# A change to a kernel

A Trainium2 kernel in raw Bass. Each change is traced through the code before it is run; then its result is given, and at the end why.

## The inputs

From the reference program:

~~~python
kernel_name = 'mk_gnn_resnorm_d4_gnn_r64_590b6a'
~~~

The reference program's inputs, by name, type and shape:

~~~text
x: float32 [50000, 256]
src: int32 [25000]
dst: int32 [25000]
edge_type_16: int32 [25000]
edge_type_24: int32 [25000]
edge_weight: float32 [25000]
L0_gnn_W: float32 [256, 512]
L0_gnn_gamma: float32 [256]
L0_gnn_beta: float32 [256]
L1_gnn_W1: float32 [16, 64, 4, 4]
L1_gnn_root1: float32 [256, 256]
L1_gnn_bias1: float32 [256]
L1_gnn_W2: float32 [16, 64, 4, 4]
L1_gnn_root2: float32 [256, 256]
L1_gnn_bias2: float32 [256]
L2_gnn_relation_emb: float32 [24, 256]
L2_gnn_fc_w: float32 [256, 512]
L2_gnn_fc_b: float32 [256]
L3_gnn_W1: float32 [256, 256]
L3_gnn_b1: float32 [256]
L3_gnn_W2: float32 [256, 256]
L3_gnn_b2: float32 [256]
~~~

## The kernel

This version passes the check below. Parts that the changes do not touch are left out, as marked.

~~~python
from contextlib import ExitStack
import numpy as np
import concourse.bass as bass
from concourse import mybir
F32 = mybir.dt.float32
BF16 = mybir.dt.bfloat16
F16 = mybir.dt.float16
I32 = mybir.dt.int32
ALU = mybir.AluOpType
ACT = mybir.ActivationFunctionType
AX = mybir.AxisListType
P = 128
N_NODES, D, N_EDGES = 50000, 256, 25000
TILES = -(-N_NODES // P)
ROWS = TILES * P
RING = 8
HOP, OCT = 16, 8
# ... lines 18 to 21 left out
ITEM_CHUNKS = -(-(MAX_ITEMS + 3 * RING) // P)
ITEMS = ITEM_CHUNKS * P
R1, R2 = 16, 24
ROW = D + 2 * R2
GROUP = 32
CHUNK_RING = 8
CHUNK_SLOTS = 24
CHUNKS = -(-(N_EDGES // P + R1) // CHUNK_SLOTS) * CHUNK_SLOTS
# ... lines 30 to 33 left out
OTHER, NODE, KIND, WEIGHT, MESSAGE = range(5)
# ... lines 35 to 38 left out
        self.meta = sb(f"{name}_meta", [P, ITEMS, FIELDS], F32)
# ... lines 40 to 52 left out
        self.index = sb("rel_index", [P, CHUNKS], I32)
# ... lines 54 to 66 left out
    def sb(self, name, shape, dt):
        return self.ctx.enter_context(self.nc.sbuf_tensor(f"{self.name}_{name}", shape, dt))
# ... lines 69 to 80 left out
def move_tiles(sp, graph, s, tiles, source, result, target, later=(), lead=0):
# ... lines 82 to 87 left out
    def load(stream, row, slot, used=None):
        buffer, origin, loaded, done, _ = stream
# ... lines 90 to 121 left out
        sp.sem_inc(s["passed"], 1)
        for stream in streams:
            sp.wait_ge(stream[2][slot], (groups + 1 + (stream[4] - slot + RING - 1) // RING) * 16)
            sp.sem_inc(s["passed"], 1)
def gather_rows(pool, graph, s, index, gathered, source, extra=0, field=OTHER, count=N_NODES):
    limit = pool.alloc_register(f"limit_{s['name']}")
# ... lines 128 to 136 left out
        both = slice(slot, slot + 2)
# ... lines 138 to 140 left out
        pool.sem_inc(s["passed"], 1)
# ... lines 142 to 152 left out
            pool.sem_inc(s["passed"], 1)
# ... lines 154 to 156 left out
        pool.sem_inc(s["passed"], 1)
# ... lines 158 to 160 left out
        pool.sem_inc(s["passed"], 1)
def ring_sems(ph, x_done, g_done="g_done", residual=False):
    s = {k: ph.sem(k) for k in ("zeroed", "out_ready", "passed", "g_zeroed", "index_copied")}
    s["in_x"] = [ph.sem(f"in_x{k}") for k in range(RING)]
    s["in_g"] = [ph.pool_dma_sem(f"in_g{k}") for k in range(PAIRS)]
    s["stored"] = [ph.sem(f"stored{k}") for k in range(RING)]
    if residual:
        s["in_res"] = [ph.sem(f"in_res{k}") for k in range(RING)]
# ... lines 169 to 174 left out
    def step(self, instruction):
        self.count += 1
        instruction.then_inc(self.sem, 1)
        self.eng.wait_ge(self.sem, self.count)
# ... lines 179 to 182 left out
        self.item_id = sb("item_id", [P, ITEM_CHUNKS], F32)
# ... lines 184 to 187 left out
        self.ones = sb("ones", [P, P], F32)
        self.ones_b = sb("ones_b", [P, P], BF16)
        self.zeros_b = sb("zeros_b", [P, P], BF16)
        self.ident = sb("ident", [P, P], F32)
        self.ident_b = sb("ident_b", [P, P], BF16)
        self.before = sb("before", [P, P], BF16)
# ... lines 194 to 196 left out
        made, numbered, spared = ph.sem("made"), ph.sem("numbered"), ph.sem("spared")
# ... lines 198 to 259 left out
        s_hot, s_hist, s_start = ph.sem("hot"), ph.sem("hist"), ph.sem("start")
# ... lines 261 to 345 left out
                    chain.step(dve.tensor_tensor(b["base"][:], b["end"][:], b["count"][:], ALU.subtract))
# ... lines 347 to 444 left out
def make_items(nc, c, graphs, item_records, item_rows):
    with Phase(nc, "items") as ph:
# ... lines 447 to 449 left out
        base = ph.sb("base", [P, ITEM_CHUNKS], F32)
# ... lines 451 to 457 left out
        with nc.Block() as block:
            @block.vector
            def _(dve):
                chain = Chain(dve, s_v)
                for o in range(2):
                    b = graphs[o].buckets
                    n = TILES
                    for q in range(ITEM_CHUNKS):
# ... lines 466 to 468 left out
                        for what, out in (("base", base), ("end", end)):
                            chain.step(dve.scalar_tensor_tensor(junk[:, 0:n], c.iota[:, 0:n], tile_id[:, o, q:q + 1],
                                                                b[what][:, 0:n], ALU.is_equal, ALU.mult,
                                                                accum_out=out[:, q:q + 1]))
# ... lines 473 to 505 left out
def pass_wait(eng, s, sem, value):
    eng.wait_ge(sem, value)
    eng.sem_inc(s["passed"], 1)
def one_hot(dve, c, graph, out, item, weight, sem):
    dve.tensor_scalar(out, c.iota[:, 0:P], graph.meta[:, bass.ds(item, 1), NODE],
                      weight, ALU.is_equal, ALU.mult).then_inc(sem, 1)
class Pair:
    def __init__(self, group, n):
        self.number = group * PAIRS + n
        self.item = group * RING + 2 * n
        self.slot = 2 * n % RING
        self.lap = group + n // PAIRS
        self.both = slice(self.slot, self.slot + 2)
    def each(self):
        return [(self.item + q, self.slot + q) for q in range(2)]
    def wait(self, eng, sem):
        eng.wait_ge(sem, self.number + 1)
# ... lines 523 to 525 left out
    for _ in range(n):
        pe.matmul(spare, c.ones_b[:], c.zero_row[:], start=True, stop=True)
def run_pairs(eng, graph, steps):
    groups = load_groups(eng, graph)
    for n in range(-max(ahead for _, ahead in steps), 0):
        for step, ahead in steps:
            if n + ahead >= 0:
                step(Pair(0, n + ahead))
    with eng.Fori(0, groups) as g:
        for n in range(PAIRS):
            for step, ahead in steps:
                step(Pair(g, n + ahead))
class Norm:
# ... lines 539 to 545 stand in the diff
        self.eps = eps
    def centre(self, dve, pair):
        dve.tensor_scalar(self.minus_mean[:, pair.both], self.sum[:, pair.both], -1.0 / D, None, ALU.mult)\
# ... lines 549 to 555 stand in the diff
        self.square(act, pair, values)
        pair.wait_items(act, self.squared)
        act.activation(self.sd[:, pair.both], self.squares[:, pair.both], ACT.Sqrt, scale=1.0 / D, bias=self.eps[:])\
# ... lines 559 to 562 left out
    def shift(self, dve, pair):
# ... lines 564 to 566 left out
    def apply(self, act, s, pair, result, values, scale=None, done=None):
        pass_wait(act, s, self.shifted, pair.number + 1)
        for _, k in pair.each():
            act.wait_ge(s["stored"][k], (pair.lap + 1) * 16)
            act.activation(result[:, k, 0:D], values[:, k, :], ACT.Identity,
                           scale=(self.scale if scale is None else scale)[:, k:k + 1], bias=self.bias[:, k:k + 1])\
                .then_inc(s["out_ready"] if done is None else done, 1)
def mean_layer(nc, c, graph, w, gamma, beta, eps, x_in, x_out):
    with Phase(nc, "l0") as ph:
        x, gathered, agg_t, x_t, products, scaled, shifted, summed, result = (
            ph.sb(k, [P, RING, D], F32) for k in ("x", "gathered", "agg_t", "x_t", "products", "scaled", "shifted",
                                                  "summed", "result"))
        index = ph.sb("index", [P, RING, 1], I32)
        hot = ph.sb("hot", [P, RING, P], F32)
# ... lines 581 to 637 left out
                def evacuate(pair):
                    for j, k in pair.each():
                        act.wait_ge(s["turned"], j + 1)
                        act.copy(x_t[:, k, :], ps_x[k % 2]).then_inc(s["xt"], 1)
# ... lines 642 to 675 left out
def count_edges(nc, c, graphs, all_node_rows, relations, rel_source):
    HALF = RING // 2
    graph, node_rows = graphs[1], all_node_rows[1]
    with Phase(nc, "count") as ph:
        hot = ph.sb("hot", [P, RING, P], BF16)
# ... lines 681 to 684 left out
        row = ph.sb("row", [P, 2, RING, P], F16)
        hot_t = ph.sb("hot_t", [P, 2, RING, P], F32)
# ... lines 687 to 690 left out
        ps_e = [ph.ps(f"e{h}", [P, 2 * D])[:, 0:RING * R1] for h in range(2)]
        s = {k: ph.sem(k) for k in ("made", "counted", "taken", "zeroed", "passed", "turned", "named", "named_out",
                                    "summed", "hot_t", "kind2", "looked", "own", "shared", "chain", "last")}
# ... lines 694 to 698 left out
        LISTS = 20
# ... lines 700 to 735 left out
                    sp.sem_inc(s["passed"], 1)
# ... lines 737 to 760 left out
                dve.sem_inc(s["passed"], 1)
# ... lines 762 to 767 left out
                    dve.sem_inc(s["passed"], 1)
                    dve.tensor_scalar(hot_t[:, h], row[:, h], c.item_id[:, 0:1], None, ALU.is_equal).then_inc(s["hot_t"], 1)
# ... lines 770 to 832 left out
def message_phase(nc, c, relations, name, blocks, x_in, messages):
    with Phase(nc, name) as ph:
        R = CHUNK_RING
        wide = ph.sb("wide", [P, 2, R1, P], F32)
        gathered, message = ph.sb("gathered", [P, CHUNK_SLOTS, D], F32), ph.sb("message", [P, R, D], F32)
        x_t = ph.sb("x_t", [P, R, D], F32)
        ps_x = [ph.ps(f"x{k}", [P, 2, D]) for k in range(2)]
        ps_m = [ph.ps(f"m{k}", [P, 2, D]) for k in range(2)]
# ... lines 841 to 844 left out
        s_passed = ph.sem("passed")
# ... lines 846 to 933 left out
def relation_layer(nc, c, graph, name, root, bias, eps, x_in, messages, x_out, residual=None, project=None):
    with Phase(nc, name) as ph:
        x, gathered, x_t, total, biased = (
            ph.sb(k, [P, RING, D], F32) for k in ("x", "gathered", "x_t", "total", "biased"))
        result = ph.sb("result", [P, RING, D if project is None else ROW], F32)
        res, summed = (None, None) if residual is None else (ph.sb(k, [P, RING, D], F32) for k in ("res", "summed"))
        index = ph.sb("index", [P, RING, 1], I32)
        hot = ph.sb("hot", [P, RING, P], F32)
# ... lines 942 to 954 left out
        norm = Norm(ph, "norm", eps) if residual is not None else None
# ... lines 956 to 969 left out
                def add_up(pair, q):
                    j, k = pair.each()[q]
                    if q == 0:
                        pass_wait(dve, s, s["b_done"], pair.item + 2)
                    dve.wait_ge(s["total"], j + 1)
                    dve.scalar_tensor_tensor(total[:, k, :], total[:, (k - 1) % RING, :],
                                             graph.keep[:, bass.ds(j, 1)], ps_b[k // 2 % 2][:, k % 2, :],
                                             ALU.mult, ALU.add).then_inc(s["total"], 1)
# ... lines 978 to 1005 left out
                    dve.sem_inc(s["out_ready"], s["ready_from"])
# ... lines 1007 to 1015 left out
                def evacuate(pair):
                    pair.wait_items(act, s["turned"])
                    for j, k in pair.each():
                        act.activation(x_t[:, k, :], ps_x[k // 2 % 2][:, k % 2, :], ACT.Copy,
                                       scale=graph.first[:, bass.ds(j, 1)]).then_inc(s["xt"], 1)
# ... lines 1021 to 1079 left out
        x, gathered, agg_t, x_t, mix_t, biased, leaky, summed, result = (
            ph.sb(k, [P, RING, D], F32) for k in ("x", "gathered", "agg_t", "x_t", "mix_t", "biased", "leaky", "summed",
                                                  "result"))
        index = ph.sb("index", [P, RING, 1], I32)
        hot = ph.sb("hot", [P, RING, P], F32)
        squares = ph.sb("squares", [P, 2, D], F32)
        square_sum, length, guarded, inverse = (ph.sb(k, [P, RING], F32) for k in ("square_sum", "length", "guarded",
                                                                                   "inverse"))
# ... lines 1088 to 1094 left out
        norm = Norm(ph, "norm", eps)
# ... lines 1096 to 1137 left out
                def add(pair):
                    pair.wait(dve, s["inverted"])
                    for j, k in pair.each():
                        dve.scalar_tensor_tensor(summed[:, k, :], leaky[:, k, :], inverse[:, k:k + 1], x[:, k, :],
                                                 ALU.mult, ALU.add, accum_out=norm.sum[:, k:k + 1]).then_inc(s["summed"], 1)
# ... lines 1143 to 1155 left out
                def evacuate(pair):
                    for j, k in pair.each():
                        act.wait_ge(s["turned"], j + 1)
                        act.copy(x_t[:, k, :], ps_x[k % 2]).then_inc(s["xt"], 1)
                def measure(pair):
                    for j, k in pair.each():
                        act.wait_ge(s["leaky"], j + 1)
                        act.activation(squares[:, k % 2, :], leaky[:, k, :], ACT.Square, accum_out=square_sum[:, k:k + 1])\
                            .then_inc(s["squared"], 1)
                    pair.wait_items(act, s["squared"])
                    act.activation(length[:, pair.both], square_sum[:, pair.both], ACT.Sqrt).then_inc(s["rooted"], 1)
# ... lines 1167 to 1196 left out
MASK = -1e30
FLOOR = -1e29
TINY = 1e-24
LN_SCALE = 16
class InverseRoot:
    def __init__(self, ph, name):
        self.v, self.log, self.y, self.a, self.b, self.root = (
            ph.sb(f"{name}_{k}", [P, HOP], F32) for k in ("v", "log", "y", "a", "b", "root"))
        self.have_v, self.logged, self.first, self.s_a, self.s_b, self.done = (
            ph.sem(f"{name}_{k}") for k in ("have_v", "logged", "first", "s_a", "s_b", "done"))
    def guess(self, act, shift, pair):
        pair.wait(act, self.have_v)
        act.activation(self.log[:, pair.both], self.v[:, pair.both], ACT.Ln, scale=float(2 ** LN_SCALE)).then_inc(self.logged, 1)
        pair.wait(act, self.logged)
        act.activation(self.y[:, pair.both], self.log[:, pair.both], ACT.Exp, scale=-0.5, bias=shift[:])\
            .then_inc(self.first, 1)
    def square(self, dve, pair):
        pair.wait(dve, self.first)
        dve.tensor_tensor(self.a[:, pair.both], self.y[:, pair.both], self.y[:, pair.both], ALU.mult).then_inc(self.s_a, 1)
    def weigh(self, dve, pair):
        pair.wait(dve, self.s_a)
        dve.scalar_tensor_tensor(self.b[:, pair.both], self.a[:, pair.both], -0.5, self.v[:, pair.both], ALU.mult, ALU.mult)\
            .then_inc(self.s_b, 1)
    def improve(self, dve, pair):
        pair.wait(dve, self.s_b)
        dve.scalar_tensor_tensor(self.root[:, pair.both], self.b[:, pair.both], 1.5, self.y[:, pair.both], ALU.add, ALU.mult)\
            .then_inc(self.done, 1)
class Octet:
    def __init__(self, group, n):
        self.number = group * 2 + n
        self.item = group * HOP + OCT * n
        self.base = OCT * (n % 2)
        self.half = n % 2
        self.lap = group + n // 2
        self.both = slice(self.base, self.base + OCT)
        self.dynamic = not isinstance(self.number, int)
    def each(self):
        return [(self.item + q, self.base + q) for q in range(OCT)]
    def after(self, n):
        return self.dynamic or self.number >= n
    def wait(self, eng, sem):
        eng.wait_ge(sem, self.number + 1)
    def wait_items(self, eng, sem):
        eng.wait_ge(sem, self.item + OCT)
def load_hops(eng, graph):
    return (load_groups(eng, graph) + 1) // 2
def run_octets(eng, graph, steps):
    hops = load_hops(eng, graph)
    for n in range(-max(ahead for _, ahead in steps), 0):
        for step, ahead in steps:
            if n + ahead >= 0:
                step(Octet(0, n + ahead))
    with eng.Fori(0, hops) as g:
# ... lines 1250 to 1255 stand in the diff
    with Phase(nc, name) as ph:
        x = ph.sb("x", [P, HOP, ROW], F32)
        gathered = ph.sb("gathered", [P, HOP, ROW], F32)
        index = ph.sb("index", [P, 2, OCT], I32)
        row = ph.sb("row", [P, HOP, P], F16)
# ... lines 1261 to 1278 stand in the diff
        ps_e = ph.ps("e", [P, OCT, P])
        ps_x = ph.ps("x", [P, 2, D])
        ps_spare = ps_x[:].rearrange("p k d -> p (k d)")[:, 0:TILES + 1]
# ... lines 1282 to 1292 stand in the diff
        in_g = [ph.pool_dma_sem(f"in_g{k}") for k in range(4)]
        inv = InverseRoot(ph, "inv")
        if last_hop:
            norm, inv2 = Norm(ph, "norm", None, HOP), InverseRoot(ph, "inv2")
        with nc.Block() as block:
            @block.sync
            def _(sp):
                regs = {n: [sp.alloc_register(f"{name}_row_{n}_{k}") for k in range(OCT)] for n in ("store", "x", "res")}
                def rows_of(n, field, octet):
                    sp.load(regs[n], graph.table[0:1, field, bass.ds(octet.item, OCT)])
# ... lines 1303 to 1309 stand in the diff
                def load_x(octet):
                    rows = rows_of("x", LOAD, octet)
                    if octet.after(2):
                        sp.wait_ge(s["y"], octet.item - OCT)
                        sp.sem_inc(s["passed"], 1)
                    for q in range(OCT):
                        sp.dma_start(x[:, octet.base + q, :], x_in[bass.ds(rows[q], P), :]).then_inc(in_x[octet.half], 16)
                def load_res(octet):
                    rows = rows_of("res", LOAD, octet)
                    if octet.after(1):
                        sp.wait_ge(s["summed"], octet.item)
                        sp.sem_inc(s["passed"], 1)
                    for q in range(OCT):
                        sp.dma_start(res[:, q, :], residual[bass.ds(rows[q], P), 0:D]).then_inc(in_res[octet.half], 16)
# ... lines 1324 to 1329 left out
                hops = load_hops(sp, graph)
# ... lines 1331 to 1335 left out
                load_x(Octet(0, 1))
                if last_hop:
                    load_res(Octet(0, 0))
                load_names(Octet(0, 2))
                load_names(Octet(0, 3))
                load_x(Octet(0, 2))
                load_names(Octet(0, 4))
                if last_hop:
                    load_res(Octet(0, 1))
                with sp.Fori(0, hops) as g:
                    for n in range(2):
                        load_x(Octet(g, n + 3))
                        load_names(Octet(g, n + 5))
                        store(Octet(g, n))
                        if last_hop:
                            load_res(Octet(g, n + 2))
                for k in range(HOP):
                    sp.wait_ge(s["stored"][k], (hops + 1) * 16)
                    sp.sem_inc(s["passed"], 1)
                for h in range(2):
                    sp.wait_ge(in_x[h], (hops + (2 - h)) * (OCT * 16))
                    sp.sem_inc(s["passed"], 1)
                    sp.wait_ge(in_row[h], (hops + (3 - h)) * 16)
                    sp.sem_inc(s["passed"], 1)
                    if last_hop:
                        sp.wait_ge(in_res[h], (hops + 1) * (OCT * 16))
                        sp.sem_inc(s["passed"], 1)
            @block.gpsimd
            def _(pool):
                limit = pool.alloc_register(f"limit_{name}")
                pool.reg_mov(limit, N_NODES - 1)
# ... lines 1367 to 1381 stand in the diff
                hops = load_hops(pool, graph)
                for n in range(3):
                    gather(Octet(0, n))
                with pool.Fori(0, hops) as g:
                    for n in range(2):
                        gather(Octet(g, n + 3))
                for k in range(4):
                    pool.wait_ge(in_g[k], (hops + (2 - k // 2)) * 64)
                    pool.sem_inc(s["passed"], 1)
            @block.vector
            def _(dve):
# ... lines 1393 to 1402 stand in the diff
                        .then_inc(s["kind"], 1)
                def scores(o):
                    for h in range(2):
                        pass_wait(dve, s, in_g[o.half * 2 + h], (o.lap + 1) * 64)
                    o.wait(dve, s["looked"])
                    dve.tensor_tensor(both[:], ps_a, gathered[:, o.both, D:D + R2], ALU.add).then_inc(s["both"], 1)
                    pass_wait(dve, s, s["kind"], o.number + 1)
                    o.wait(dve, s["both"])
                    dve.tensor_tensor(own[:], both[:], kind[:, o.both, :], ALU.mult).then_inc(s["own"], 1)
                    o.wait(dve, s["own"])
                    dve.tensor_reduce(plain[:], own[:], AX.X, ALU.add).then_inc(s["plain"], 1)
# ... lines 1414 to 1451 stand in the diff
                    if o.after(1):
                        pass_wait(dve, s, s["wrapped"] if o.half == 0 else s["top"], o.lap if o.half == 0 else o.number)
                    o.wait(dve, s["peak"])
                    dve.tensor_tensor_scan(top[:, o.base + 1:o.base + 1 + OCT], restart[:, bass.ds(o.item, OCT)], peak[:],
                                           top[:, o.base:o.base + 1], ALU.add, ALU.max).then_inc(s["top"], 1)
                    o.wait(dve, s["top"])
# ... lines 1458 to 1476 stand in the diff
                def finish(o):
                    dve.wait_ge(s["projected"], o.number * 4 + 4)
                    dve.tensor_tensor(result[:, o.both, D:], ps_p, w.heads_bias[:].unsqueeze(1).broadcast_to([P, OCT, 2 * R2]),
                                      ALU.add).then_inc(s["out_ready"], OCT)
                def add_residual(o):
# ... lines 1482 to 1486 left out
                def centre(o):
                    o.wait_items(dve, s["summed"])
                    norm.centre(dve, o)
                def have_variance(o):
                    o.wait_items(dve, norm.squared)
                    dve.tensor_scalar(inv2.v[:, o.both], norm.squares[:, o.both], 1.0 / D, EPS, ALU.mult, ALU.add)\
                        .then_inc(inv2.have_v, 1)
                def shift_bias(o):
                    o.wait(dve, inv2.done)
                    dve.tensor_tensor(norm.bias[:, o.both], norm.minus_mean[:, o.both], inv2.root[:, o.both],
# ... lines 1497 to 1517 stand in the diff
                def measure(o, first, n):
                    for j, k in o.each()[first:first + n]:
                        act.wait_ge(s["y"], j + 1)
                        act.activation(squares[:, k % OCT, :], y[:, k, :], ACT.Square, accum_out=total_sq[:, k:k + 1])\
                            .then_inc(s["squared"], 1)
# ... lines 1523 to 1541 stand in the diff
                act.preload_act_table_set("natural_log_exp_and_others")
                act.wait_ge(s["zeroed"], 2)
                if not last_hop:
# ... lines 1545 to 1601 stand in the diff
                def turn(o, n):
                    pe.wait_ge(s["scaled"], o.item + (2 * n + 3))
                    pe.wait_ge(s["yt"], o.number * 4 + (n + 1))
# ... lines 1605 to 1608 left out
                def project(o, n):
# ... lines 1610 to 1614 left out
                            last = pe.matmul(ps_p[:, k % OCT, :], y_t[:, k % 4, f * P:(f + 1) * P], w.heads[:, f, :],
                                             start=(f == 0), stop=(f == 1))
# ... lines 1617 to 1632 stand in the diff
        self.l0 = sb("l0_w", [P, 4, D], F32)
        self.gamma, self.beta = sb("gamma", [P, D], F32), sb("beta", [P, D], F32)
        self.root = [sb(f"root{k}", [P, 2, D], F32) for k in range(2)]
        self.bias = [sb(f"l1_bias{k}", [P, D], F32) for k in range(2)]
# ... lines 1637 to 1641 left out
        self.shift = sb("shift", [P, 1], F32)
# ... lines 1643 to 1702 left out
        def sb(name, shape, dt):
            return ctx.enter_context(nc.sbuf_tensor(name, shape, dt))
# ... lines 1705 to 1759 left out
~~~

## The check

Each version is built for the chip and then run in the instruction-level simulator with its race detector on. The run must end, and the outputs must be finite and agree with the reference within bounds. A version can fail by a data race, a semaphore race, a deadlock, NaN or inf, wrong values, a read of memory that it has not written, or a refusal by the build. The simulator fills memory that was never written with NaN and refuses most reads of bytes that still belong to an earlier tile.

## Change 1, to the kernel above

~~~diff
--- before.py
+++ after.py
@@ -539,7 +539,7 @@
     def __init__(self, ph, name, eps, slots=RING):
         self.sum, self.minus_mean, self.squares, self.sd, self.scale, self.bias = (
             ph.sb(f"{name}_{k}", [P, slots], F32) for k in ("sum", "minus_mean", "squares", "sd", "scale", "bias"))
-        self.junk_slots = 2 if slots == RING else OCT
+        self.junk_slots = 2 if slots == RING else 4
         self.junk = ph.sb(f"{name}_junk", [P, self.junk_slots, D], F32)
         self.centred, self.squared, self.rooted, self.scaled, self.shifted = (
             ph.sem(f"{name}_{k}") for k in ("centred", "squared", "rooted", "scaled", "shifted"))
@@ -549,7 +549,9 @@
             .then_inc(self.centred, 1)
     def square(self, act, pair, values):
         pair.wait(act, self.centred)
-        for _, k in pair.each():
+        for q, (j, k) in enumerate(pair.each()):
+            if self.junk_slots == 4 and q >= 4:
+                act.wait_ge(self.squared, j - 3)
             act.activation(self.junk[:, k % self.junk_slots, :], values[:, k, :], ACT.Square, bias=self.minus_mean[:, k:k + 1],
                            accum_out=self.squares[:, k:k + 1]).then_inc(self.squared, 1)
     def spread(self, act, pair, values):
@@ -1250,6 +1252,8 @@
         for n in range(2):
             for step, ahead in steps:
                 step(Octet(g, n + ahead))
+def part(step, n):
+    return lambda o: step(o, n)
 def attention_hop(nc, c, graph, name, node_rows, w, x_in, x_out, residual=None):
     last_hop = residual is not None
     width = D if last_hop else ROW
@@ -1261,18 +1265,17 @@
         hot_t = ph.sb("hot_t", [P, HOP, P], F32)
         mask = ph.sb("mask", [P, HOP, P], BF16)
         kind = ph.sb("kind", [P, HOP, R2], F32)
-        hot = ph.sb("hot", [P, OCT, P], F32)
+        chance, hot = ph.sb("chance", [P, OCT, P], F32), ph.sb("hot", [P, OCT, P], F32)
         agg = ph.sb("agg", [P, OCT, D], F32)
         y = ph.sb("y", [P, HOP, D], F32)
         result = ph.sb("result", [P, HOP, width], F32)
         both, own = ph.sb("both", [P, OCT, R2], F32), ph.sb("own", [P, OCT, R2], F32)
         plain, score, old_top = ph.sb("plain", [P, OCT], F32), ph.sb("score", [P, HOP], F32), ph.sb("old_top", [P, OCT], F32)
         peak, top = ph.sb("peak", [P, OCT], F32), ph.sb("top", [P, HOP + 1], F32)
-        minus, expo = ph.sb("minus", [P, 2, 2 * OCT], F32), ph.sb("expo", [P, 2, 2 * OCT], F32)
-        denom, guarded, inverse, total_sq = (ph.sb(k, [P, HOP], F32) for k in ("denom", "guarded", "inverse", "total_sq"))
+        minus, shrink, below = (ph.sb(k, [P, 2, OCT], F32) for k in ("minus", "shrink", "below"))
+        share, denom, guarded, inverse, total_sq = (ph.sb(k, [P, HOP], F32) for k in ("share", "denom", "guarded", "inverse", "total_sq"))
         squares = ph.sb("squares", [P, OCT, D], F32)
         restart = ph.sb("restart", [P, ITEMS], F32)
-        away = ph.sb("away", [P, 1], F32)
         res = ph.sb("res", [P, OCT, D], F32) if last_hop else None
         y_t = None if last_hop else ph.sb("y_t", [P, 4, D], F32)
         ps_g = ph.ps("g", [P, OCT, D])
@@ -1282,11 +1285,9 @@
         ps_s = ph.ps("s", [P, 2 * D])
         ps_a = ps_s[:, 0:OCT * R2].rearrange("p (k r) -> p k r", r=R2)
         ps_p = ps_s[:, 0:OCT * 2 * R2].rearrange("p (k r) -> p k r", r=2 * R2)
-        ps_m = ps_s[:, OCT * 2 * R2:OCT * 2 * R2 + OCT]
-        ps_d = [ps_e[:, h * 4, 0:4] for h in range(2)]
         s = {k: ph.sem(k) for k in (
             "zeroed", "g_zeroed", "passed", "index_copied", "out_ready", "hot", "kind", "masked", "looked", "both", "own", "plain",
-            "score", "e_done", "peak", "top", "wrapped", "old_top", "shrink", "m_looked", "minus", "expo", "made",
+            "score", "e_done", "peak", "top", "wrapped", "old_top", "minus", "below", "shrunk", "chance", "p_turned", "made",
             "agg_done", "agg", "den", "guarded", "inverted", "y", "squared", "scaled", "turned", "yt", "projected", "summed")}
         s["stored"] = [ph.sem(f"stored{k}") for k in range(HOP)]
         in_row, in_x, in_res = ([ph.sem(f"{n}{k}") for k in range(2)] for n in ("in_row", "in_x", "in_res"))
@@ -1303,7 +1304,7 @@
                     return [sp.snap(r, min_val=0, max_val=ALL_ROWS - P) for r in regs[n]]
                 def load_names(octet):
                     if octet.after(2):
-                        sp.wait_ge(s["hot"], octet.number - 1)
+                        sp.wait_ge(s["masked"], octet.number - 1)
                         sp.sem_inc(s["passed"], 1)
                     sp.dma_start(row[:, octet.both, :], node_rows[bass.ds(octet.item, OCT), :].partition_broadcast(P))\
                         .then_inc(in_row[octet.half], 16)
@@ -1367,15 +1368,15 @@
                 pool.memset(gathered[:], 0.0).then_inc(s["g_zeroed"], 1)
                 pool.wait_ge(s["g_zeroed"], 1)
                 def gather(octet):
-                    if octet.after(2):
-                        pool.wait_ge(s["agg_done"], octet.item - OCT)
-                        pool.sem_inc(s["passed"], 1)
                     pool.tensor_copy(index[:, octet.half, :], graph.meta[:, bass.ds(octet.item, OCT), OTHER].bitcast(I32))\
                         .then_inc(s["index_copied"], 1)
                     pool.wait_ge(s["index_copied"], octet.number + 1)
                     pool.sem_inc(s["passed"], 1)
                     for q in range(OCT):
                         k = octet.base + q
+                        if octet.after(2) and q % 4 == 0:
+                            pool.wait_ge(s["agg_done"], octet.item + (q + 4 - 2 * OCT))
+                            pool.sem_inc(s["passed"], 1)
                         pool.indirect_dma_start(gathered[:, k, :], None, x_in[0:N_NODES, :],
                                                 bass.IndirectOffsetOnAxis(ap=index[:, octet.half, q:q + 1], axis=0),
                                                 bounds_check=limit, oob_is_err=False).then_inc(in_g[k // 4], 16)
@@ -1393,10 +1394,12 @@
                 def find_nodes(o):
                     pass_wait(dve, s, in_row[o.half], (o.lap + 1) * 16)
                     if o.after(2):
-                        pass_wait(dve, s, s["m_looked"], o.number - 1)
-                        pass_wait(dve, s, s["masked"], o.number - 1)
+                        pass_wait(dve, s, s["looked"], o.number - 1)
+                        pass_wait(dve, s, s["e_done"], o.number - 1)
                     dve.tensor_scalar(hot_t[:, o.both, :], row[:, o.both, :], c.item_id[:, 0:1], None, ALU.is_equal)\
                         .then_inc(s["hot"], 1)
+                    dve.tensor_scalar(mask[:, o.both, :], row[:, o.both, :], c.item_id[:, 0:1], MASK, ALU.not_equal, ALU.mult)\
+                        .then_inc(s["masked"], 1)
                     dve.tensor_tensor(kind[:, o.both, :],
                                       graph.meta[:, bass.ds(o.item, OCT), KIND].unsqueeze(2).broadcast_to([P, OCT, R2]),
                                       c.iota[:, 0:R2].unsqueeze(1).broadcast_to([P, OCT, R2]), ALU.is_equal)\
@@ -1414,38 +1417,36 @@
                     o.wait(dve, s["plain"])
                     dve.scalar_tensor_tensor(score[:, o.both], plain[:], 0.2, plain[:], ALU.mult, ALU.max)\
                         .then_inc(s["score"], 1)
-                def add(o):
+                def add_up(o, h):
+                    if h == 0:
+                        pass_wait(dve, s, s["shrunk"], o.number + 1)
+                    pass_wait(dve, s, s["agg_done"], o.item + h * 4 + 4)
+                    for j, k in o.each()[h * 4:h * 4 + 4]:
+                        dve.wait_ge(s["agg"], j + 1)
+                        dve.scalar_tensor_tensor(agg[:, k % OCT, :], agg[:, (k - 1) % OCT, :],
+                                                 shrink[:, o.half, k % OCT:k % OCT + 1], ps_g[:, k % OCT, :],
+                                                 ALU.mult, ALU.add).then_inc(s["agg"], 1)
+                def divide(o):
+                    pass_wait(dve, s, s["shrunk"], o.number + 1)
+                    pass_wait(dve, s, s["chance"], o.item + OCT)
+                    before = (o.base - 1) % HOP
                     if o.after(1):
-                        pass_wait(dve, s, s["out_ready"] if last_hop else s["scaled"], o.item - (OCT - 1))
-                    for h in range(2):
-                        quad = o.each()[h * 4:h * 4 + 4]
-                        q4 = slice(quad[0][1], quad[0][1] + 4)
-                        pass_wait(dve, s, s["agg_done"], o.item + h * 4 + 4)
-                        def add_up(j, k):
-                            dve.wait_ge(s["agg"], j + 1)
-                            dve.scalar_tensor_tensor(agg[:, k % OCT, :], agg[:, (k - 1) % OCT, :],
-                                                     expo[:, o.half, OCT + k % OCT:OCT + k % OCT + 1],
-                                                     ps_g[:, k % OCT, :], ALU.mult, ALU.add).then_inc(s["agg"], 1)
-                        def add_self(j, k):
-                            dve.wait_ge(s["agg"], j + 2)
-                            dve.scalar_tensor_tensor(y[:, k, :], agg[:, k % OCT, :], inverse[:, k:k + 1], x[:, k, 0:D],
-                                                     ALU.mult, ALU.add).then_inc(s["y"], 1)
-                        add_up(*quad[0])
-                        before = (q4.start - 1) % HOP
-                        dve.wait_ge(s["den"], o.number * 2 + h)
-                        dve.tensor_tensor_scan(denom[:, q4], expo[:, o.half, OCT + h * 4:OCT + h * 4 + 4],
-                                               ps_d[h], denom[:, before:before + 1], ALU.mult, ALU.add)\
-                            .then_inc(s["den"], 1)
-                        add_up(*quad[1])
-                        dve.wait_ge(s["den"], o.number * 2 + (h + 1))
-                        dve.tensor_scalar(guarded[:, q4], denom[:, q4], 1e-30, None, ALU.max).then_inc(s["guarded"], 1)
-                        add_up(*quad[2])
-                        dve.wait_ge(s["guarded"], o.number * 2 + (h + 1))
-                        dve.reciprocal(inverse[:, q4], guarded[:, q4]).then_inc(s["inverted"], 1)
-                        add_up(*quad[3])
-                        pass_wait(dve, s, s["inverted"], o.number * 2 + (h + 1))
-                        for j, k in quad:
-                            add_self(j, k)
+                        dve.wait_ge(s["den"], o.number)
+                    dve.tensor_tensor_scan(denom[:, o.both], shrink[:, o.half, :], share[:, o.both],
+                                           denom[:, before:before + 1], ALU.mult, ALU.add).then_inc(s["den"], 1)
+                    o.wait(dve, s["den"])
+                    dve.tensor_scalar(guarded[:, o.both], denom[:, o.both], 1e-30, None, ALU.max).then_inc(s["guarded"], 1)
+                    o.wait(dve, s["guarded"])
+                    dve.reciprocal(inverse[:, o.both], guarded[:, o.both]).then_inc(s["inverted"], 1)
+                def add_self(o, h):
+                    if h == 0:
+                        o.wait(dve, s["inverted"])
+                        if o.after(1):
+                            pass_wait(dve, s, s["out_ready"] if last_hop else s["scaled"], o.item - (OCT - 1))
+                    for j, k in o.each()[h * 4:h * 4 + 4]:
+                        dve.wait_ge(s["agg"], j + 2)
+                        dve.scalar_tensor_tensor(y[:, k, :], agg[:, k % OCT, :], inverse[:, k:k + 1], x[:, k, 0:D],
+                                                 ALU.mult, ALU.add).then_inc(s["y"], 1)
                 def maximum(o):
                     o.wait(dve, s["e_done"])
                     dve.tensor_reduce(peak[:], ps_e[:], AX.X, ALU.max).then_inc(s["peak"], 1)
@@ -1458,19 +1459,12 @@
                     dve.tensor_tensor(old_top[:], top[:, o.both], restart[:, bass.ds(o.item, OCT)], ALU.add)\
                         .then_inc(s["old_top"], 1)
                     o.wait(dve, s["old_top"])
-                    dve.tensor_tensor(minus[:, o.half, OCT:], old_top[:], top[:, o.base + 1:o.base + 1 + OCT], ALU.subtract)\
-                        .then_inc(s["shrink"], 1)
+                    dve.tensor_scalar(below[:, o.half, :], top[:, o.base + 1:o.base + 1 + OCT], -1.0, -FLOOR, ALU.mult, ALU.min)\
+                        .then_inc(s["below"], 1)
+                    dve.tensor_tensor(minus[:, o.half, :], old_top[:], top[:, o.base + 1:o.base + 1 + OCT], ALU.subtract)\
+                        .then_inc(s["minus"], 1)
                     if o.half == 1:
                         dve.tensor_copy(top[:, 0:1], top[:, HOP:HOP + 1]).then_inc(s["wrapped"], 1)
-                def differ(o):
-                    o.wait(dve, s["m_looked"])
-                    dve.tensor_tensor(minus[:, o.half, 0:OCT], score[:, o.both], ps_m, ALU.subtract).then_inc(s["minus"], 1)
-                def weigh(o):
-                    pass_wait(dve, s, s["expo"], o.number + 1)
-                    if o.after(1):
-                        pass_wait(dve, s, s["agg_done"], o.item)
-                    for j, k in o.each():
-                        one_hot(dve, c, graph, hot[:, k % OCT, :], j, expo[:, o.half, k % OCT:k % OCT + 1], s["made"])
                 def have_square(o):
                     o.wait_items(dve, s["squared"])
                     dve.tensor_scalar(inv.v[:, o.both], total_sq[:, o.both], TINY, None, ALU.max).then_inc(inv.have_v, 1)
@@ -1497,21 +1491,22 @@
                                       ALU.mult).then_inc(norm.shifted, 1)
                 for buffer in (agg, denom, top):
                     dve.memset(buffer[:], 0.0)
-                dve.memset(away[:], MASK).then_inc(s["zeroed"], 1)
+                dve.drain().then_inc(s["zeroed"], 1)
                 dve.tensor_scalar(restart[:], graph.keep[:], -2 * MASK, 2 * MASK, ALU.mult, ALU.add).then_inc(s["zeroed"], 1)
                 dve.wait_ge(s["zeroed"], 2)
                 dve.sem_inc(s["agg"], 1)
                 dve.sem_inc(s["out_ready"], 1)
                 if last_hop:
-                    steps = [(scores, 2), (add, 1), (have_variance, 0), (find_nodes, 3), (have_square, 1),
-                             (lambda o: inv2.square(dve, o), 0), (lambda o: inv.square(dve, o), 1),
-                             (lambda o: inv2.weigh(dve, o), 0), (lambda o: inv.weigh(dve, o), 1),
-                             (lambda o: inv2.improve(dve, o), 0), (lambda o: inv.improve(dve, o), 1), (shift_bias, 0),
-                             (maximum, 2), (add_residual, 1), (centre, 1), (differ, 2), (weigh, 2)]
+                    steps = [(add_residual, 0), (scores, 2), (divide, 1), (part(add_up, 0), 1), (centre, 0), (part(add_up, 1), 1),
+                             (part(add_self, 0), 1), (part(add_self, 1), 1), (have_variance, 0), (maximum, 2), (find_nodes, 3),
+                             (have_square, 1), (lambda o: inv2.square(dve, o), 0), (lambda o: inv2.weigh(dve, o), 0),
+                             (lambda o: inv2.improve(dve, o), 0), (lambda o: inv.square(dve, o), 1),
+                             (lambda o: inv.weigh(dve, o), 1), (shift_bias, 0), (lambda o: inv.improve(dve, o), 1)]
                 else:
-                    steps = [(scores, 2), (add, 1), (finish, 0), (maximum, 2), (find_nodes, 3), (have_square, 1), (differ, 2),
+                    steps = [(divide, 1), (scores, 2), (part(add_up, 0), 1), (part(add_self, 0), 1), (part(add_up, 1), 1),
+                             (maximum, 2), (part(add_self, 1), 1), (find_nodes, 3), (finish, 0), (have_square, 1),
                              (lambda o: inv.square(dve, o), 1), (lambda o: inv.weigh(dve, o), 1),
-                             (lambda o: inv.improve(dve, o), 1), (weigh, 2)]
+                             (lambda o: inv.improve(dve, o), 1)]
                 run_octets(dve, graph, steps)
             @block.scalar
             def _(act):
@@ -1523,19 +1518,26 @@
                 def evacuate(o, n):
                     act.wait_ge(s["turned"], o.number * 4 + (n + 1))
                     act.copy(y_t[:, n % 2 * 2:n % 2 * 2 + 2, :], ps_x[:]).then_inc(s["yt"], 1)
-                def exponentials(o):
-                    pass_wait(act, s, s["shrink"], o.number + 1)
+                def decay(o):
                     o.wait(act, s["minus"])
-                    act.activation(expo[:, o.half, :], minus[:, o.half, :], ACT.Exp).then_inc(s["expo"], 1)
-                def leave_out(o):
-                    pass_wait(act, s, s["hot"], o.number + 1)
-                    if o.after(2):
-                        pass_wait(act, s, s["e_done"], o.number - 1)
-                    act.activation(mask[:, o.both, :], hot_t[:, o.both, :], ACT.Identity, scale=-MASK, bias=away[:])\
-                        .then_inc(s["masked"], 1)
-                def scale_rows(o):
+                    act.activation(shrink[:, o.half, :], minus[:, o.half, :], ACT.Exp).then_inc(s["shrunk"], 1)
+                def chances(o, h):
+                    if h == 0:
+                        pass_wait(act, s, s["below"], o.number + 1)
+                    if o.after(1):
+                        act.wait_ge(s["p_turned"], o.number * 2 + (h - 1))
+                    for j, k in o.each()[h * 4:h * 4 + 4]:
+                        act.activation(chance[:, k % OCT, :], ps_e[:, k % OCT, :], ACT.Exp,
+                                       bias=below[:, o.half, k % OCT:k % OCT + 1], accum_out=share[:, k:k + 1])\
+                            .then_inc(s["chance"], 1)
+                def take_chances(o, h):
+                    act.wait_ge(s["p_turned"], o.number * 2 + (h + 1))
+                    if o.after(1):
+                        pass_wait(act, s, s["agg_done"], o.item + (h * 4 + 4 - OCT))
+                    act.copy(hot[:, h * 4:h * 4 + 4, :], ps_e[:, h * 4:h * 4 + 4, :]).then_inc(s["made"], 1)
+                def scale_rows(o, h):
                     pass_wait(act, s, inv.done, o.number + 1)
-                    for j, k in o.each():
+                    for j, k in o.each()[h * 4:h * 4 + 4]:
                         act.wait_ge(s["stored"][k], (o.lap + 1) * 16)
                         act.activation(result[:, k, 0:D], y[:, k, :], ACT.Copy, scale=inv.root[:, k:k + 1])\
                             .then_inc(s["scaled"], 1)
@@ -1545,57 +1547,52 @@
                     act.sem_inc(s["scaled"], 1)
                     act.sem_inc(s["yt"], 1)
                 if last_hop:
-                    steps = [(lambda o: norm.square(act, o, y), 0), (lambda o: measure(o, 0, OCT), 1),
+                    steps = [(lambda o: norm.square(act, o, y), 0), (lambda o: measure(o, 0, OCT), 1), (decay, 2),
                              (lambda o: inv2.guess(act, w.shift, o), 0), (lambda o: inv.guess(act, w.shift, o), 1),
-                             (leave_out, 3), (lambda o: norm.apply(act, s, o, result, y, inv2.root), 0),
-                             (exponentials, 2)]
+                             (part(chances, 0), 2), (part(chances, 1), 2), (part(take_chances, 0), 2), (part(take_chances, 1), 2),
+                             (lambda o: norm.apply(act, s, o, result, y, inv2.root), 0)]
                 else:
-                    steps = [(lambda o: evacuate(o, 0), 0), (lambda o: evacuate(o, 1), 0), (lambda o: measure(o, 0, 2), 1),
-                             (lambda o: evacuate(o, 2), 0), (lambda o: measure(o, 2, 2), 1), (lambda o: evacuate(o, 3), 0),
-                             (lambda o: measure(o, 4, 4), 1), (lambda o: inv.guess(act, w.shift, o), 1),
-                             (exponentials, 2), (leave_out, 3), (scale_rows, 1)]
+                    steps = [(part(evacuate, 0), 0), (lambda o: measure(o, 0, 4), 1), (part(evacuate, 1), 0), (part(evacuate, 2), 0),
+                             (part(chances, 0), 2), (part(evacuate, 3), 0), (part(chances, 1), 2), (lambda o: measure(o, 4, 4), 1),
+                             (decay, 2), (lambda o: inv.guess(act, w.shift, o), 1), (part(take_chances, 0), 2),
+                             (part(scale_rows, 0), 1), (part(take_chances, 1), 2), (part(scale_rows, 1), 1)]
                 run_octets(act, graph, steps)
             @block.tensor
             def _(pe):
                 def aggregate(o, n):
-                    if n == 0:
-                        o.wait(pe, s["peak"])
-                        for h in range(2):
-                            pe.wait_ge(in_g[o.half * 2 + h], (o.lap + 1) * 64)
-                            pe.sem_inc(s["passed"], 1)
+                    if n % 2 == 0:
+                        pe.wait_ge(s["made"], o.number * 2 + (n // 2 + 1))
+                        pe.wait_ge(in_g[o.half * 2 + n // 2], (o.lap + 1) * 64)
+                        pe.sem_inc(s["passed"], 1)
                     for j, k in o.each()[2 * n:2 * n + 2]:
-                        pe.wait_ge(s["made"], j + 1)
                         if o.after(1):
                             pe.wait_ge(s["agg"], o.item + (2 * n + 3 - OCT))
-                        pe.matmul(ps_g[:, k % OCT, :], hot[:, k % OCT, :], gathered[:, k, 0:D], start=True, stop=True)
-                        pe.matmul(ps_d[n // 2][:, k % 4:k % 4 + 1], hot[:, k % OCT, :], c.ones[:, 0:1], start=True, stop=True)\
+                        pe.matmul(ps_g[:, k % OCT, :], hot[:, k % OCT, :], gathered[:, k, 0:D], start=True, stop=True)\
                             .then_inc(s["agg_done"], 1)
                 def spread(o):
                     o.wait(pe, s["score"])
                     o.wait(pe, s["masked"])
-                    if o.after(1):
-                        pe.wait_ge(s["peak"], o.number)
                     for h in range(2):
                         first = o.base + h * 4
                         if o.after(1):
-                            pe.wait_ge(s["den"], o.number * 2 + (h - 1))
+                            pe.wait_ge(s["made"], o.number * 2 + (h - 1))
                         pe.matmul(ps_e[:, h * 4:h * 4 + 4, :], c.ident_b[:], mask[:, first:first + 4, :], start=True, stop=False)
                         for q in range(4):
                             last = pe.matmul(ps_e[:, h * 4 + q, :], score[:, first + q:first + q + 1].broadcast_to([P, P]),
                                              c.ident[:], start=False, stop=(q == 3))
                     last.then_inc(s["e_done"], 1)
-                def look_up_top(o):
-                    o.wait(pe, s["top"])
-                    if o.after(1):
-                        pe.wait_ge(s["minus"], o.number)
-                    for j, k in o.each():
-                        last = pe.matmul(ps_m[:, k % OCT:k % OCT + 1], hot_t[:, k, :], top[:, k + 1:k + 2], start=True, stop=True)
-                    last.then_inc(s["m_looked"], 1)
+                def turn_chances(o, h):
+                    pe.wait_ge(s["chance"], o.item + h * 4 + 4)
+                    for q in range(4):
+                        last = pe.transpose(ps_e[:, h * 4 + q, :], chance[:, h * 4 + q, :], c.ident[:])
+                    last.then_inc(s["p_turned"], 1)
                 def look_up(o):
                     o.wait(pe, s["hot"])
                     pe.wait_ge(in_x[o.half], (o.lap + 1) * (OCT * 16))
                     if o.after(1):
-                        pe.wait_ge(s["minus"], o.number)
+                        pe.wait_ge(s["both"], o.number)
+                    if o.after(3) and not last_hop:
+                        pe.wait_ge(s["out_ready"], o.item - 15)
                     for j, k in o.each():
                         last = pe.matmul(ps_a[:, k % OCT, :], hot_t[:, k, :], x[:, k, D + R2:], start=True, stop=True)
                     last.then_inc(s["looked"], 1)
@@ -1617,16 +1614,14 @@
                     last.then_inc(s["projected"], 1)
                 def fill(o, n):
                     keep_busy(pe, c, ps_spare, n)
-                def part(step, n):
-                    return lambda o: step(o, n)
                 if last_hop:
-                    steps = [(part(aggregate, n), 1) for n in range(4)] + [(spread, 2), (part(fill, 24), 2), (look_up_top, 2),
-                                                                           (part(fill, 6), 2), (look_up, 3)]
+                    steps = [(part(aggregate, n), 1) for n in range(4)] + [(spread, 2), (part(fill, 30), 2), (look_up, 3),
+                                                                           (part(turn_chances, 0), 2), (part(turn_chances, 1), 2)]
                 else:
-                    steps = [(part(aggregate, 0), 1), (part(turn, 0), 0), (part(aggregate, 1), 1), (part(project, 0), 0),
-                             (part(turn, 1), 0), (part(aggregate, 2), 1), (part(project, 1), 0), (part(turn, 2), 0),
-                             (part(aggregate, 3), 1), (part(project, 2), 0), (part(turn, 3), 0), (spread, 2),
-                             (part(project, 3), 0), (part(fill, 8), 0), (look_up_top, 2), (look_up, 3)]
+                    steps = [(part(aggregate, 0), 1), (part(aggregate, 1), 1), (part(turn, 0), 0), (part(aggregate, 2), 1),
+                             (part(aggregate, 3), 1), (part(turn, 1), 0), (spread, 2), (part(project, 0), 0), (part(turn, 2), 0),
+                             (part(project, 1), 0), (part(project, 2), 0), (part(turn, 3), 0), (part(turn_chances, 0), 2),
+                             (part(project, 3), 0), (part(turn_chances, 1), 2), (look_up, 3)]
                 run_octets(pe, graph, steps)
 class Weights:
     def __init__(self, sb):
~~~

### Trace

1. The diff, hunk by hunk.
 - `Norm.__init__`: `junk_slots` for 16 slots goes from 8 to 4. `Norm.square`: waits on `squared` from `q >= 4`.
 - `part` becomes a module function.
 - Buffers: `chance` added; `minus`/`expo` become `minus`, `shrink`, `below` `[P, 2, OCT]`; `share` added; `away` dropped.
 - `ps_m`, `ps_d` dropped; semaphores `shrink`, `m_looked`, `expo` go; `below`, `shrunk`, `chance`, `p_turned` come.
 - `load_names` waits on `masked`.
 - `gather`: the index copy moves ahead of the `agg_done` wait, which is split by quad.
 - `find_nodes` makes `mask` on VectorE with new waits.
 - `add` is split into `add_up`, `divide`, `add_self`; `differ` and `weigh` go; `maximum` writes `below` and `minus`.
 - A drain replaces the `away` memset; VectorE step lists change, with `add_residual` and `centre` going from ahead 1 to ahead 0.
 - ScalarE: `decay`, `chances`, `take_chances`, split `scale_rows`, new lists.
 - TensorE: `aggregate`, `spread`, `turn_chances`, `look_up`, new lists.

2. Arithmetic. `spread` gives `ps_e[node, item, edge] = mask + score[edge]`. `below = min(-top, 1e29)`, so a masked cell becomes exp(-1e30 + 1e29 or lower) = 0, and a node with no edge has share 0. `shrink = exp(old_top - top)`, at most 1. `denom = denom * shrink + share`. The transpose turns `chance` into edge by node, and `hot` is then a legal `lhsT`. No NaN follows: `guarded` is at least 1e-30.

3. `junk` with 4 slots: items q and q+4 share a slot. Does the wait cover it? Before item j, `self.squared >= j - 3` means items 0..j-4 are done. For q < 4 the previous octet was passed by `norm.apply`, whose `shifted` follows `have_variance`, which waits on all eight squares. Closed.

4. PSUM `ps_e`, two banks. `spread(o)` on bank h waits for `made >= 2o + h - 1`, the value that `take_chances(o-1, h)` leaves. `maximum` reads both banks after `e_done`; `chances` starts after `below`, which follows `peak`. `turn_chances(o, 0)` waits for `chance >= item + 4`, by which time ScalarE reads bank 1 only. `take_chances(o, h)` waits for `p_turned >= 2o + h + 1`. No bank is met by two engines. The Trainium skill (PSUM page) requires separation by bank and quadrant, which these waits give.

5. `ps_g`: two items per bank. `aggregate(1, 0)` waits for `agg >= 8 + 3 - 8 = 3`. With the initial 1, that is items 0 and 1 consumed, the same bank. `add_up` waits for the four matmuls of its quad. Closed.

6. `ps_s`: `look_up(o)` waits for `both >= o`, so `scores(o-1)` has read `ps_a`. In the first hop it also waits for `out_ready >= 8o - 15`; for o = 3 that is 9 = 1 + 8, `finish(0)`. `project(0)` comes after `spread(2)`, which waits for `score`, so `scores(2)` has read `ps_a`. Closed.

7. SBUF reuse. `chance` quad h: `p_turned >= 2o + h - 1` is the previous transpose of that quad. `hot` quad: `agg_done >= item + 4h + 4 - 8`. `mask`: `e_done >= o - 1`. `hot_t`: `looked >= o - 1`. `row`: `masked` is on the later of its two readers. `below(o)` is written after `divide(o-1)` saw all `chance` of o-1. `share` is written before `divide` reads it, by `accum_out`. All closed.

8. Index copy in `gather`. `index[:, half]` is rewritten for octet o before any wait of that octet. The last Pool wait, in octet o-1 at q = 4, is `agg_done >= 8(o-1) + 8 - 16 = 8o - 16`, which covers octets up to o-3. Do octet o-2's indirect DMAs still need the index bytes? The offsets are consumed by Pool's descriptor generation, which precedes the copy in Pool's program order. The Trainium skill does not say when that read ends relative to the following Pool instruction. Possible race, not certain.

9. First hop, waits in order. Prologue n = -2: `scores(0)`, `spread(0)`, `maximum(0)`, `chances(0)`, `turn_chances(0)`, `take_chances(0)` chain forward. n = -1: `measure(0, 0, 4)` needs y = 4, given by `add_self(0, 0)` before `maximum(1)`. Body 0: `evacuate(0, 1)` needs `turn(0, 1)`, after `aggregate(1, 3)`, whose made = 4 and agg = 9 exist. `chances(2, 0)` needs `spread(2)`, placed before `project(0, 0)`. `project(0, 3)` follows `turn_chances(2, 0)`, and `evacuate(0, 3)` follows `chances(2, 0)`. No cycle among the printed waits; those of `project` are partly left out.

10. End of the loops, with H hops and octets 0 to 2H-1 at ahead 0. SP's last `load_x` is octet 2H+2: `y >= 8(2H+1)`; `add_self` at ahead 1 reaches octet 2H, so y = 16H+8. Met. Last `load_names` is 2H+4: `masked >= 2H+3`; `find_nodes` at ahead 3 reaches octet 2H+2, so 2H+3. Met. Last `gather` is 2H+2: `agg_done >= 16H+16+8-16 = 16H+8`; `aggregate` reaches octet 2H. Met.

11. Same test for `load_res` in the last hop. The SP loop still ends with `load_res(Octet(g, n + 2))`. At g = H-1, n = 1 the octet is 2H+1, and `sp.wait_ge(s["summed"], octet.item)` asks for 8(2H+1) = 16H+8. Before the change `(add_residual, 1)` ran octets 0 to 2H, giving 16H+8 exactly. Now `(add_residual, 0)` runs octets 0 to 2H-1.

12. Is `summed` offset by an initial increment? The VectorE setup prints `dve.sem_inc(s["agg"], 1)` and `dve.sem_inc(s["out_ready"], 1)` only. The body of `add_residual` is left out, but `centre` uses `o.wait_items(dve, s["summed"])`, item + 8, and `load_res` of octet 1 waits for 8: one per item with no offset. The total is therefore 16H, 8 short. With H = 2: needed 40, reached 32. The early trips do not hang: `load_res(1)` waits for 8, given by `add_residual(0)` at the start of body 0.

13. Can anything raise `summed` afterwards? VectorE leaves `run_octets` after its last octet, and no SP line after the loop is reached. SP stays in its last trip, and the block never ends. This is a consequence of the step moving while its prefetch did not.

14. Remaining points. `dve.drain()` with an increment signals idle by the PSUM page, so the three memsets are done. `chance` adds 4 KiB and `junk` returns 4 KiB in the last hop. Operands are legal: the ScalarE bias is a `[P, 1]` slice, and one PSUM input is used per VectorE instruction.

15. Ranking. The index overwrite in step 8 is earlier but only possible. The shortfall in step 11 is certain on every schedule: SP waits for 16H+8 on a semaphore that stops at 16H. The forecast is a hang in the last hop.

Verdict before the run: it deadlocks (chance of passing: 5 in 100).

### Result

The version failed with a data race.

~~~text
RaceCondition: Single-core race (core 0)
WRITE(l2a_index) without proper synchronization with prior op READ(l2a_index) that updates l2a_in_g0 to 16, but this WRITE only waited on l2a_in_g0 >= 0 since its last clear or decrement (628 increments before that are not counted).
Prior Instruction I-10671 :  PL DMACopy out=[dt.float32@l2a_gathered_set:[[4864, 128], [1, 304]]] in=[dt.float32@x2_set:[[304, 50000], [1, 304]], dt.int32@l2a_index_set:[[16, 128], [1, 1]], R[Pool_limit_l2a]] queue=qPoolDynamic mode=Copy oob_is_err=False cce_op=AluOpType.bypass single_packet=False ant_dge_precooked=False  update:S[l2a_in_g0]+=16
Current Instruction I-10690 :  PL TensorCopy out=[dt.int32@l2a_index_set:[[16, 128], [1, 8]]] in=[dt.int32@by_src_meta_set+80:[[3200, 128], [5, 8]]]  update:S[l2a_index_copied]++1
~~~

## Trying a fix

Step 8 found it: `TensorCopy` I-10690 overwrites `l2a_index` while `DMACopy` I-10671 may still read it, because `l2a_in_g0` is unwaited. Its octet's two `in_g` counts must precede the copy. Step 11's `load_res` shortfall is mended too, with its final `in_res` count.

~~~diff
--- before.py
+++ after.py
@@ -1342,6 +1342,4 @@
                 load_x(Octet(0, 2))
                 load_names(Octet(0, 4))
-                if last_hop:
-                    load_res(Octet(0, 1))
                 with sp.Fori(0, hops) as g:
                     for n in range(2):
@@ -1350,5 +1348,5 @@
                         store(Octet(g, n))
                         if last_hop:
-                            load_res(Octet(g, n + 2))
+                            load_res(Octet(g, n + 1))
                 for k in range(HOP):
                     sp.wait_ge(s["stored"][k], (hops + 1) * 16)
@@ -1360,5 +1358,5 @@
                     sp.sem_inc(s["passed"], 1)
                     if last_hop:
-                        sp.wait_ge(in_res[h], (hops + 1) * (OCT * 16))
+                        sp.wait_ge(in_res[h], (hops + (1 - h)) * (OCT * 16))
                         sp.sem_inc(s["passed"], 1)
             @block.gpsimd
@@ -1369,4 +1367,8 @@
                 pool.wait_ge(s["g_zeroed"], 1)
                 def gather(octet):
+                    if octet.after(2):
+                        for h in range(2):
+                            pool.wait_ge(in_g[octet.half * 2 + h], octet.lap * 64)
+                            pool.sem_inc(s["passed"], 1)
                     pool.tensor_copy(index[:, octet.half, :], graph.meta[:, bass.ds(octet.item, OCT), OTHER].bitcast(I32))\
                         .then_inc(s["index_copied"], 1)
~~~

Before octet o's copy, `octet.lap * 64` on both semaphores counts all eight gathers of octet o-2, already issued, so Pool cannot block itself, and the quad waits stay. `load_res` now ends at octet 2H, needing 16H of `summed`, which VectorE reaches; the halves receive H+1 and H loads. The main risk is another fault of this wide rewrite, behind the early stop or in the left-out lines of `add_residual` or `project`. Chance of passing: 66 in 100.

The patched version passed the check.

The patched version passed; it was not run on a chip. The two `in_g` waits cure the index race and keep the agg_done wait split by quad. The `load_res` hunks were not tested alone, and the shortfall they mend rests on the left-out body of `add_residual`. From octet 2 on, octet o's `res` load now stands after `store(o-1)`, not after `store(o-2)`.

## Why change 1 failed

The checker's message gives the rule: an indirect DMA's index read ends at its completion semaphore, not at Pool's program order. Before the change, octet 2's copy first waited for `agg_done >= 8`, which TensorE reaches only after `in_g` of octet 0. Chip harm is unclear: the Trainium skill (GPSIMD page) makes consecutive Pool instructions no barrier between cores, while octet 1's `index_copied` wait may place octet 0's descriptor generation earlier.

The trace in hindsight. Step 8 reached the right lines but left them as "Possible race, not certain", because it let Pool's program order count as possible protection. Its own count, 8o - 16, covers octets up to o-3 and so showed octet o-2 uncovered. For o = 2 it gives 0, and octets 0 and 1 contain no `agg_done` wait at all. Under the checker's rule the race is therefore certain, in the prologue.

Step 15 then ranked it below a stall at the end of the last hop, although the race comes in the prologue of the hop `l2a`.

The shortfall of steps 11 and 12 (16H+8 wanted, 16H given) follows from the printed waits if `add_residual` raises `summed` once per item. The failing run stopped before it could show, and the patched version removes it together with the race, so no run decides it.

To carry over. When a wait is moved below the rewrite of an indirect DMA's index buffer, check at every reuse of the buffer, from the first on, that a wait reached through that DMA's completion semaphore precedes the rewrite; issue order on Pool does not satisfy the checker.
